# A change to a kernel

A Trainium2 kernel in raw Bass. Each change is traced through the code before it is run; then its result is given, and at the end why.

## The inputs

From the reference program:

~~~python
kernel_name = 'mk_gps_d1_gnn_r32_6d92fe'
~~~

The reference program's inputs, by name, type and shape:

~~~text
x: float32 [625, 1024]
src: int32 [10000]
dst: int32 [10000]
L0_gnn_W: float32 [4, 1024, 256]
L0_gnn_a_l: float32 [4, 256]
L0_gnn_a_r: float32 [4, 256]
L0_mix_w_qkv: float32 [1024, 3072]
L0_mix_w_o: float32 [1024, 1024]
L0_ffn_weight: float32 [1024, 1024]
L0_ffn_bias: float32 [1024]
~~~

## The kernel

This version passes the check below. Parts that the changes do not touch are left out, as marked.

~~~python
import concourse.bass as bass
from concourse import mybir
from contextlib import ExitStack
def gps_layer(nc, x, edges, a_lr, weights, ffn_weights, bias, out):
    f32, f32r, bf16 = mybir.dt.float32, mybir.dt.float32r, mybir.dt.bfloat16
    f16, i16, i32, fp8 = mybir.dt.float16, mybir.dt.int16, mybir.dt.int32, mybir.dt.float8e4
    ALU, ACT = mybir.AluOpType, mybir.ActivationFunctionType
    AX = mybir.AxisListType
    ds = bass.ds
    N, D = x.shape
    P = 125
    NT = N // P
    KT = D // 128
    HEADS, F = 4, 256
    CH = 512
    DK, PAIR = 64, 128
    NPAIR = D // PAIR
# ... lines 18 to 20 left out
    QUAD = 4
    assert NT * P == N and ET * P == E
    SPART = (N + 2) // 3
    NB = NT * 3
    UT = 2
    USLOTS = UT * 128
    UNITS = (E + NB * (USLOTS - 1)) // USLOTS
    TILES = UNITS * UT
    ULOAD = 4
    UPAD = (UNITS + ULOAD - 1) // ULOAD * ULOAD
    BATCH, TWO = 8, 2
    BG = BATCH // TWO
# ... lines 33 to 39 stand in the diff
    NEG = -1.0e38
    NEG_FLOOR = -4.0e37
    SLOPE, LN_EPS, DEN_EPS = 0.2, 1e-5, 1e-6
    Z_CH, KV_CH = 2, 4
    N1 = N // 2 // 2 * 2
# ... lines 45 to 51 stand in the diff
    with ctx:
        base = (nc.sbuf_base + 31) // 32 * 32
        AREA = 60480
        RAW, WHI, WLO = 126016, 134208, 142400
        KVO, CNT, MSK, ELB, GAT = 150592, 154752, 161024, 167296, 172320
        PHI, TERN, TMP, FRAW, IOTA, END = 174752, 184992, 193184, 203424, 207520, 208800
        ctx.enter_context(nc.sbuf_tensor("arena", [128, END], mybir.dt.uint8))
        def at(name, shape, dtype, offset):
            return nc.alloc_sbuf_tensor_at(name, shape, dtype, offset=base + offset)
        def sb(name, shape, dtype=f32):
            return ctx.enter_context(nc.sbuf_tensor(name, shape, dtype))
# ... lines 63 to 70 stand in the diff
        member = at("member", [P, NB * ET], f16, AREA + 2400)
        upto = at("upto", [P, 1 + NB * ET], f32, AREA + 4800)
        place = at("place", [P, NB, ET], f32, AREA + 9632)
        edge_t = at("edge_t", [P, 10, ET], f32, AREA + 14432)
        edge_i = at("edge_i", [P, 2, ET], i32, AREA + 17632)
        edge_v = at("edge_v", [P, ET], i16, AREA + 18272)
        edge_c = at("edge_c", [P, ET], f16, AREA + 18432)
        edge_p = at("edge_p", [P, ET], f16, AREA + 18592)
        row_tot = at("row_tot", [P, NB], f16, AREA + 18752)
        bucket = at("bucket", [P, 8, NB], f32, AREA + 18784)
        below = at("below", [P, P], f16, AREA + 19264)
        ones_h = at("ones_h", [P, P], f16, AREA + 19520)
        unit_b = at("unit_b", [P, UPAD, NB], f32, AREA + 19776)
        unit_t = at("unit_t", [P, 4, UPAD], f32, AREA + 23136)
# ... lines 85 to 98 stand in the diff
        wo_lo = at("wo_lo", [128, KT, D], f32r, AREA + 32768)
        w_raw = at("w_raw", [128, QUAD, CH], f32, RAW)
        w_hi = at("w_hi", [128, QUAD, CH], f32r, WHI)
        w_lo = at("w_lo", [128, QUAD, CH], f32r, WLO)
        tern = at("tern", [128, KT, D], fp8, TERN)
        kv_blocks = at("kv_blocks", [128, NPAIR, PAIR + 2], f32, KVO)
        counts = at("counts", [P, NT, N], i16, CNT)
        no_edge = at("no_edge", [P, NT, N], bf16, MSK)
        el_rows = at("el_rows", [P, 2, N], f32, ELB)
        q_t = at("q_t", [128, NPAIR, N], f32, CNT)
        score = at("score", [P, 2, N], f32, GAT)
        exp_a = at("exp_a", [P, N], f32, GAT + 5024)
        exp_b = at("exp_b", [P, N], f32, GAT + 7552)
        prob = at("prob", [P, 2, N], f32, GAT + 10080)
        pt_hi = at("pt_hi", [P, NT, P], f32r, GAT + 15104)
# ... lines 114 to 120 stand in the diff
        bias_sb = at("bias_sb", [P, D], f32, PHI)
        quant_t = at("quant_t", [128, 2, KT, 128], bf16, PHI + 4096)
        tmp = at("tmp", [P, NT, CH], f32, TMP)
        rows = at("rows", [P, 2, D], f32, TMP)
        ident = sb("ident", [128, 128])
        ident_bf = sb("ident_bf", [128, 128], bf16)
        ones = sb("ones", [128, 128])
        zeros = sb("zeros", [P, CH], f16)
        bn = sb("bn", [P, 4, 6])
        mv = sb("mv", [P, 2])
        ln = sb("ln", [P, NT, 9])
        elr = sb("elr", [P, NT, 2 * HEADS])
# ... lines 133 to 138 left out
        abs_sum = sb("abs_sum", [128, NU + 1])
        scales = sb("scales", [128, 8])
        ps = ctx.enter_context(nc.psum_tensor("ps", [128, 8, 512], f32))
        pt_ps = ps[:, 5:8, :].rearrange("p b (c q) -> p (b c) q", q=128)
        AGG = 7
        def sem(name):
            return ctx.enter_context(nc.semaphore(name))
# ... lines 146 to 154 left out
        routes, route_used = sem("routes"), sem("route_used")
# ... lines 156 to 158 left out
        bank_free = sem("bank_free")
# ... lines 160 to 167 left out
        proj_done = sem("proj_done")
        z_hi_ready, z_used = sem("z_hi_ready"), sem("z_used")
        el = sem("el")
# ... lines 171 to 192 left out
        PARTS = [(0, CH), (CH, D)]
        LAST_PARTS = [(0, CH), (CH, CH + CH // 2), (CH + CH // 2, D)]
        NUNIT = HEADS * NT
# ... lines 196 to 200 left out
        def row_ps(t, b):
            return ps[:, (5, 3, 1)[t % 3] + b, :].rearrange("p (c q) -> p c q", q=128)[:, :, :P]
        def stream_q(i):
            return RQ + i if i < QUAD else RQ + QUAD + 2 * (i - QUAD) + 1
        def stream_o(i):
            return RQ + QUAD + 2 * i if i < NU - QUAD else RQ + NU + i
        NSTREAM = RQ + 2 * NU
        EARLY = RQ + QUAD
        PB = [3, 3, 2]
# ... lines 210 to 213 left out
        def quant_bank(b):
            return ps[:, 6 + b, :256].bitcast(bf16)
        block = ctx.enter_context(nc.Block())
        @block.sync
        def _(sp):
# ... lines 219 to 228 left out
            def load_quad(q, z=False):
                for s in range(QUAD):
# ... lines 231 to 234 left out
                    sp.dma_start(w_raw[:, s, :], weights[ds(q * QUAD + s, 1)].rearrange("a p n -> p (a n)"))\
# ... lines 236 to 238 left out
            for lo, hi in CUTS:
                sp.dma_start(alr[lo:hi, :, :], bass.AP(a_lr.tensor, 0, [[0, hi - lo], [D, 2], [1, D]])).then_inc(alr_in, 16)
            QA = EARLY // QUAD + 1
            load_quad(1)
            for q in range(2, 2 + ZU // QUAD):
                load_quad(q, z=True)
            with sp.Fori(2 + ZU // QUAD, QA) as q:
# ... lines 246 to 249 left out
            with sp.Fori(QA, NSTREAM // QUAD) as q:
                load_quad(q)
                for s in range(2):
                    u = q * 2 + (s + 2 - 2 * QA)
                    sp.wait_ge(f_tern, u - 1)
                    sp.dma_start(f_raw[:, s, :], ffn_weights[ds(u, 1)].rearrange("a p n -> p (a n)"))\
                      .then_inc(f_in[s], 16)
            for u in range(2 + 2 * (NSTREAM // QUAD - QA), NU):
# ... lines 258 to 260 left out
            for lo, hi in CUTS:
                sp.dma_start(bias_sb[lo:hi, :], bass.AP(bias.tensor, 0, [[0, hi - lo], [1, D]])).then_inc(bias_in, 16)
# ... lines 263 to 269 left out
        def _(pool):
# ... lines 271 to 281 left out
            def lo_quad(q):
                for s in range(QUAD):
                    pool.wait_ge(w_hi_ready, q * QUAD + (s + 1))
                    pool.tensor_tensor(w_lo[:, s, :], w_raw[:, s, :], w_hi[:, s, :].bitcast(f32),
                                       ALU.subtract).then_inc(w_ready, 1)
            lo_quad(0)
            pool.memset(kv_blocks[:], 0.0).then_inc(kv_zero, 1)
            pool.wait_ge(w_lo_z, ZU)
            pool.sem_inc(w_ready, ZU)
            with pool.Fori(1 + ZU // QUAD, EARLY // QUAD) as q:
                lo_quad(q)
            def lo_q(i):
                pool.wait_ge(w_hi_ready, stream_q(i) + 1)
                pool.tensor_tensor(w_lo[:, i % QUAD, :], w_raw[:, stream_q(i) % QUAD, :],
                                   w_hi[:, i % QUAD, :].bitcast(f32), ALU.subtract).then_inc(w_ready, 1)
            def lo_o(i):
                c, k = i // KT, i % KT
                pool.wait_ge(w_hi_ready, stream_o(i) + 1)
                pool.tensor_tensor(wo_lo[:, k, c * CH:(c + 1) * CH], w_raw[:, stream_o(i) % QUAD, :],
                                   wo_hi[:, k, c * CH:(c + 1) * CH].bitcast(f32),
                                   ALU.subtract).then_inc(w_ready, 1)
            for i in range(NU):
                lo_o(i)
                if i + QUAD < NU:
                    lo_q(i + QUAD)
            pool.wait_ge(bias_in, 2 * 16)
            for t in range(NT):
                pool.wait_ge(centred_in, t + 1)
                for lo in range(0, D, D // 4):
                    sl = slice(lo, lo + D // 4)
                    pool.tensor_tensor(x_sb[:, t, sl], x_sb[:, t, sl], bias_sb[:, sl], ALU.add).then_inc(biased, 1)
        @block.scalar
        def _(act):
            def hi_unit(slot):
                act.activation(w_hi[:, slot, :], w_raw[:, slot, :], ACT.Copy).then_inc(w_hi_ready, 1)
# ... lines 317 to 325 left out
            def split_rows(t):
                for b in range(2):
                    act.wait_ge(row_t, 2 * t + b + 1)
                    act.activation(act_hi[:, 4 * b:4 * b + 4, t * P:(t + 1) * P], row_ps(t, b),
                                   ACT.Copy).then_inc(act_hi_in, 1)
            def abs_of(u):
                act.wait_ge(f_in[u % 2], 16 * (u // 2 + 1))
                act.activation(f_raw[:, u % 2, :], f_raw[:, u % 2, :], ACT.Abs,
                               accum_out=abs_sum[:, u:u + 1]).then_inc(f_abs, 1)
                if u + 2 < NU:
                    act.wait_ge(f_abs, u + 1)
                    act.dma_start(f_raw[:, u % 2, :], ffn_weights[u + 2]).then_inc(f_in[u % 2], 16)
# ... lines 338 to 350 left out
            row(3)
            split_rows(2)
            row(4)
            split_rows(3)
            split_rows(4)
            for u in range(QUAD):
                abs_of(u)
            def step_split(ci, k, q):
                s = k % QUAD
                act.wait_ge(raw_in[s], q * 16 + 16)
                if k < KT - 1:
                    act.wait_ge(w_used, ci * (KT - 1) + (k + 1))
# ... lines 363 to 389 stand in the diff
            for b in range(3):
                n = min(2, NT - 2 * b)
# ... lines 392 to 397 stand in the diff
                    act.wait_ge(k_ready, j * NT + (nt + 1))
                    act.activation(tmp[:, nt, :], ps[:P, nt, :], ACT.Copy).then_inc(bank_free, 1)
            def exp_k(j):
                for nt in range(NT):
                    act.wait_ge(k_min, j * NT + (nt + 1))
                    act.activation(k_sb[:, nt, :], k_sb[:, nt, :], ACT.Exp).then_inc(k_exp, 1)
            def exps_of(u, un):
                b = u % 2
                act.wait_ge(st, un * 6 + 6)
                act.wait_ge(pr, un * 2 + 1)
                act.activation(exp_a[:], score[:, b, :], ACT.Exp, bias=sm[:, u, 2:3]).then_inc(exps, 1)
                act.activation(exp_b[:], score[:, b, :], ACT.Exp, bias=sm[:, u, 3:4], scale=SLOPE).then_inc(exps, 1)
            with act.Fori(0, 2) as j:
                for g in range(2 * KT):
                    if g == EL_STEP + 1:
                        act.wait_ge(el_ps, j * 2 + 2)
                        for a in range(2):
                            act.activation(el_rows[:, a, :].rearrange("p (c q) -> p c q", q=P),
                                           pt_ps[:P, a * NT:(a + 1) * NT, :P], ACT.Copy).then_inc(el_free, 1)
                        exps_of(0, j * UPS)
                    if g in UNIT_STEPS:
# ... lines 419 to 421 left out
                        act.activation(pt_hi[:], pt_ps[:P, 0:NT, :P], ACT.Copy).then_inc(pt_hi_ready, 1)
# ... lines 423 to 426 left out
                    elif g == 2 * KT - 1:
                        for nt in range(NT):
                            act.wait_ge(proj_done, (j * 2 + (Z_CH + 1)) * NT + (nt + 1))
                            act.wait_ge(ones_v, 1)
                            act.wait_ge(kv_done, j * 2 + 1)
                            act.activation(v_sb[:, nt, :, :, 0:DK],
                                           ps[:P, nt, :].rearrange("p (r h f) -> p r h f", h=2, f=DK),
                                           ACT.Copy).then_inc(bank_free, 1)
                    ci = j * 2 + (Z_CH + g // KT)
                    step_split(ci, g % KT, ci * 2 + (g % KT // QUAD + 1))
                    if g == KT - 1:
                        exp_k(j)
            def hi_at(dst, pos):
                act.wait_ge(raw_in[pos % QUAD], 16 * (pos // QUAD + 1))
                act.activation(dst, w_raw[:, pos % QUAD, :], ACT.Copy).then_inc(w_hi_ready, 1)
            def hi_q(i):
                if i + QUAD < NU:
                    if i % 2 == 0:
                        act.wait_ge(w_used, (Z_CH + KV_CH) * (KT - 1) + i // 2 + 1)
# ... lines 446 to 452 left out
            def attn_hi_part(t, b):
                act.wait_ge(attn_t, 2 * t + b + 1)
                act.activation(act_hi[:, 4 * b:4 * b + 4, t * P:(t + 1) * P],
                               ps[:, 4 + b, :].rearrange("p (c q) -> p c q", q=128)[:, :, :P],
                               ACT.Copy).then_inc(attn_hi, 1)
            act.wait_ge(agg_done, NUNIT + 1)
            act.wait_ge(kv_done, 2 * 2 + 1)
            for i in range(NU):
                hi_at(wo_hi[:, i % KT, i // KT * CH:(i // KT + 1) * CH], stream_o(i))
                hi_q(i)
                if i == NU - 1:
# ... lines 464 to 478 left out
            def round_rows(t, h):
# ... lines 480 to 482 left out
                act.activation(quant_rows[:, t % 2, h * CH:(h + 1) * CH], rows[:, t % 2, h * CH:(h + 1) * CH],
                               ACT.Copy, bias=-MAGIC).then_inc(rounded, 1)
            def copy_quant_t(t, b):
# ... lines 486 to 488 left out
                act.activation(quant_t[:, t % 2, 4 * b:4 * b + 4, :P],
                               quant_bank(b).rearrange("p (c q) -> p c q", q=128)[:, :, :P],
                               ACT.Copy).then_inc(quant_ready, 1)
            act.wait_ge(ln_b, LNB * NT)
            act.activation(ident_bf[:], ident[:], ACT.Copy).then_inc(rounded, 1)
# ... lines 494 to 502 left out
        def _(dve):
            def rstd_step(i, c, signal, n, stride=1):
# ... lines 505 to 508 left out
                elif i == 1:
                    dve.tensor_scalar(c[:, 3:4], c[:, 2:3], c[:, 0:1], c[:, 2:3],
                                      ALU.mult, ALU.mult).then_inc(signal, 1)
                elif i == 2:
# ... lines 513 to 516 left out
            def buckets():
# ... lines 518 to 523 left out
                dve.tensor_scalar(edge_t[:, 2, :], edge_t[:, 0, :], MAGIC, MAGIC, ALU.add, ALU.subtract).then_inc(edge, 1)
                dve.tensor_scalar(edge_t[:, 3, :], edge_t[:, 1, :], MAGIC, MAGIC, ALU.add, ALU.subtract).then_inc(edge, 1)
# ... lines 526 to 540 left out
            def row_sums():
# ... lines 542 to 544 left out
                dve.tensor_tensor(row_tot[:], upto[:, ET::ET], upto[:, 0:NB * ET:ET], ALU.subtract).then_inc(masks, 1)
# ... lines 546 to 555 left out
            def places():
                before, total = ps[:P, 7, :NB], ps[:P, 7, NB:2 * NB]
# ... lines 558 to 561 left out
                dve.tensor_scalar(b[1], b[0], MAGIC, MAGIC, ALU.add, ALU.subtract).then_inc(ranked, 1)
                dve.wait_ge(ranked, 2)
                dve.tensor_tensor_scan(b[2], b[1], b[1], 0.0, ALU.add, ALU.max).then_inc(ranked, 1)
                dve.tensor_tensor(b[3], before, upto[:, 0:NB * ET:ET], ALU.subtract).then_inc(ranked, 1)
                dve.wait_ge(ranked, 4)
                dve.tensor_tensor(b[4], b[2], b[1], ALU.subtract).then_inc(ranked, 1)
# ... lines 568 to 583 left out
                dve.tensor_scalar(edge_c[:], edge_t[:, 1, :], MAGIC, MAGIC, ALU.add, ALU.subtract).then_inc(ranked, 1)
                dve.wait_ge(ranked, 12)
                dve.scalar_tensor_tensor(edge_p[:], edge_c[:], -128.0, edge_t[:, 0, :], ALU.mult, ALU.add).then_inc(ranked, 1)
            def unit_columns():
# ... lines 588 to 598 left out
                dve.tensor_scalar(u[3], u[1], MAGIC, MAGIC, ALU.add, ALU.subtract).then_inc(ranked, 1)
                dve.wait_ge(ranked, 19)
                dve.scalar_tensor_tensor(unit_col[:], u[3], float(512 - 2 * SPART), u[2], ALU.mult, ALU.add).then_inc(cols_ready, 1)
            def route_onehots(i):
                slot = i % RSLOTS
                if i >= RSLOTS:
                    dve.wait_ge(route_used, i - RSLOTS + 1)
                def of(t, n):
                    return t[:, BATCH * i:BATCH * (i + 1)].rearrange("p (g o t) -> p g o t", o=1, t=TWO).broadcast_to([P, BG, n, TWO])
                def counted(n):
                    return count_iota[:P, :n, :].rearrange("p (o n) t -> p o n t", o=1).broadcast_to([P, BG, n, TWO])
                dve.tensor_tensor(route_p[:, slot], counted(128), of(edge_p, 128), ALU.is_equal).then_inc(routes, 1)
                dve.tensor_tensor(route_c[:, slot], counted(TILES), of(edge_c, TILES), ALU.is_equal).then_inc(routes, 1)
                dve.wait_ge(routes, 3 * i + 2)
                dve.tensor_tensor(route_c[:, slot], route_c[:, slot], of(edge_v.bitcast(f16), TILES), ALU.mult).then_inc(routes, 1)
            def decode():
                dve.wait_ge(route_used, NROUTE)
                dve.tensor_copy(slot_v[:], ps[:, 7, :TILES]).then_inc(slots, 1)
# ... lines 617 to 621 left out
                dve.tensor_scalar(slot_d[:], slot_f[:, 1, :], MAGIC, MAGIC, ALU.add, ALU.subtract).then_inc(slots, 1)
# ... lines 623 to 625 left out
            def count_onehots(i):
                slot, g = i % OHSLOTS, min(BATCH, TILES - BATCH * i) // TWO
                if i >= OHSLOTS:
                    dve.wait_ge(oh_used, i - OHSLOTS + 1)
                def of(t, n):
                    return t[:, BATCH * i:BATCH * i + TWO * g].rearrange("p (g o t) -> p g o t", o=1, t=TWO).broadcast_to([128, g, n, TWO])
                def counted(n):
                    return count_iota[:, :n, :].rearrange("p (o n) t -> p o n t", o=1).broadcast_to([128, g, n, TWO])
                dve.tensor_tensor(onehot_d[slot][:, :g], counted(P), of(slot_d, P), ALU.is_equal).then_inc(oh_ready, 1)
                dve.tensor_tensor(onehot_s[slot][:, :g], counted(SPART), of(slot_s, SPART), ALU.is_equal).then_inc(oh_ready, 1)
            def statistics(t):
                dve.wait_ge(x_in[t], 2 * 16)
                for h in range(2):
                    dve.bn_stats(bn[:, h, :], x_sb[:, t, h * CH:(h + 1) * CH]).then_inc(ln_s, 1)
# ... lines 640 to 650 left out
            def split_lo(t):
                for b in range(2):
                    sl = (slice(None), slice(4 * b, 4 * b + 4), slice(t * P, (t + 1) * P))
                    dve.wait_ge(act_hi_in, 2 * t + b + 1)
                    dve.tensor_tensor(act_lo[sl], row_ps(t, b), act_hi[sl].bitcast(f32), ALU.subtract).then_inc(act_ready, 1)
            def weight_lo(n):
                dve.wait_ge(w_hi_ready, n + 1)
                dve.tensor_tensor(w_lo[:, n % QUAD, :], w_raw[:, n % QUAD, :], w_hi[:, n % QUAD, :].bitcast(f32),
                                  ALU.subtract).then_inc(w_lo_z, 1)
# ... lines 660 to 668 left out
            statistics(4)
            root(3)
            split_lo(1)
            root(4)
            split_lo(2)
            row_sums()
            split_lo(3)
            split_lo(4)
            codes()
            places()
            dve.wait_ge(row_t, 2 * NT)
            dve.sem_inc(z_used, NT)
# ... lines 681 to 702 stand in the diff
                            if a == 0 and side == 0:
                                dve.wait_ge(bank_free, c * NT + (nt + 1))
# ... lines 705 to 717 stand in the diff
                        dve.wait_ge(el_ps, a + 1)
                    col = 2 * j + a
                    dve.tensor_tensor(diag[:, a, :, :],
                                      ident[:P, :P].rearrange("p (a q) -> p a q", a=1).broadcast_to([P, NT, P]),
                                      elr[:, :, col:col + 1].broadcast_to([P, NT, P]), ALU.mult).then_inc(diag_ready, 1)
            def scale_of():
                dve.wait_ge(fs_ps, 1)
                dve.tensor_scalar(scales[:, 0:1], ps[:, 7, 0:1], 1.0 / (D * D), None, ALU.mult).then_inc(fscale, 1)
                dve.wait_ge(fscale, 2)
# ... lines 727 to 757 stand in the diff
            def phi_min(j, nt):
                dve.wait_ge(bank_free, (j * 2 + Z_CH) * NT + (nt + 1))
                dve.tensor_scalar(k_sb[:, nt, :], tmp[:, nt, :], 0.0, None, ALU.min).then_inc(k_min, 1)
            def phi_end(j, nt):
                dve.wait_ge(k_exp, j * NT + (nt + 1))
                dve.scalar_tensor_tensor(k_sb[:, nt, :], tmp[:, nt, :], 1.0, k_sb[:, nt, :],
                                         ALU.add, ALU.max).then_inc(k_ready, 1)
            def scores(u, j):
                a, dt = unit(u)
                un = j * UPS + u
                er = sm[:, u, 5:6]
                s0 = un * 6
                dve.tensor_scalar(er, elr[:, dt, ds(j * 2 + (HEADS + a), 1)], 0.0, None, ALU.add).then_inc(st, 1)
                dve.tensor_tensor_reduce(
                    out=score[:, u % 2, :], in0=no_edge[:, dt, :N],
                    in1=el_rows[:, a, :], scale=1.0, scalar=2 * NEG,
                    op0=ALU.add, op1=ALU.max, accum_out=sm[:, u, 0:1]).then_inc(st, 1)
# ... lines 775 to 780 left out
                dve.tensor_tensor(sm[:, u, 2:3], er, sm[:, u, 4:5], ALU.subtract).then_inc(st, 1)
                dve.scalar_tensor_tensor(sm[:, u, 3:4], er, SLOPE, sm[:, u, 4:5],
                                         ALU.mult, ALU.subtract).then_inc(st, 1)
            def probs(u, j):
# ... lines 785 to 789 left out
                dve.tensor_tensor_reduce(out=prob[:, u % 2, :], in0=exp_a[:], in1=counts[:, dt, :N], scale=1.0,
                                         scalar=0.0, op0=ALU.mult, op1=ALU.add,
                                         accum_out=ssum[:, u:u + 1]).then_inc(pr, 1)
            def take(u, j):
                un = j * UPS + u
                dve.wait_ge(pt_hi_ready, un + 1)
                dve.tensor_tensor(pt_lo[:], pt_ps[:P, 0:NT, :P], pt_hi[:].bitcast(f32),
                                  ALU.subtract).then_inc(pt_ready, 1)
            def add_gat(u, j):
                a, dt = unit(u)
                un = j * UPS + u
                dve.tensor_scalar(rsum[:, u:u + 1], ssum[:, u:u + 1], 1e-30, None, ALU.max).then_inc(rs, 1)
                dve.wait_ge(rs, un * 2 + 1)
                dve.reciprocal(rsum[:, u:u + 1], rsum[:, u:u + 1]).then_inc(rs, 1)
                dve.wait_ge(rs, un * 2 + 2)
                dve.wait_ge(agg_done, un + 2)
# ... lines 806 to 812 stand in the diff
                scores(1, j)
                probs(0, j)
                for u in range(UPS):
                    if u == PHI_UNIT:
                        for nt in range(NT):
                            phi_min(j, nt)
                    take(u, j)
                    if u + 2 < UPS:
                        scores(u + 2, j)
                    if u + 1 < UPS:
                        probs(u + 1, j)
# ... lines 824 to 829 stand in the diff
                    for h in range(2):
                        rws = slice(h * DK, (h + 1) * DK)
                        src = ps[rws, 5 + b, :2 * (DK + 1)].rearrange("p (r f) -> p r f", f=DK + 1)
                        dst = kv_blocks[rws, ds(j * HP + 2 * b, 2), :]
                        dve.tensor_copy(dst[:, :, h * DK:(h + 1) * DK], src[:, :, :DK]).then_inc(kv_free, 1)
                        dve.tensor_copy(dst[:, :, PAIR + h:PAIR + h + 1], src[:, :, DK:DK + 1]).then_inc(kv_free, 1)
            def ternary(u):
                b, c, k = u % 2, u // KT, u % KT
                dve.wait_ge(f_in[b], 16 * ((NU + u) // 2 + 1))
                if u >= 2:
                    dve.wait_ge(f_tern, u - 1)
                dve.tensor_scalar(above[:, b, :], f_raw[:, b, :], scales[:, 1:2], None, ALU.is_gt,
                                  saturate=False).then_inc(f_above, 1)
                dve.wait_ge(f_above, u + 1)
                dve.scalar_tensor_tensor(tern[:, k, c * CH:(c + 1) * CH], f_raw[:, b, :], scales[:, 2:3],
                                         above[:, b, :], ALU.is_lt, ALU.subtract,
                                         saturate=False).then_inc(f_tern, 1)
            def attention(t, parts):
                for b in parts:
                    dve.wait_ge(num_done, 3 * t + b + 1)
                    src, dv = num_of(b), den_of(t, b)
                    dve.tensor_scalar(dv, src[:, :, PAIR:PAIR + 2], DEN_EPS, None, ALU.add).then_inc(at_den, 1)
# ... lines 852 to 854 left out
                for b in parts:
# ... lines 856 to 858 left out
                    src, dv, n = num_of(b), den_of(t, b), PB[b]
                    dst = rows[:, t % 2, 3 * b * PAIR:(3 * b + n) * PAIR].rearrange("p (r f) -> p r f", f=PAIR)
                    for h in range(2):
                        dve.tensor_tensor(dst[:, :, h * DK:(h + 1) * DK], src[:, :, h * DK:(h + 1) * DK],
                                          dv[:, :, h:h + 1].broadcast_to([P, n, DK]), ALU.mult).then_inc(attn_ready, 1)
            def num_of(b):
                return ps[:P, 7 - b, :PB[b] * (PAIR + 2)].rearrange("p (r f) -> p r f", f=PAIR + 2)
            def den_of(t, b):
                return den[:, t % 2, 6 * b:6 * b + 2 * PB[b]].rearrange("p (r h) -> p r h", h=2)
            def attn_split(t, b):
                dve.wait_ge(attn_hi, 2 * t + b + 1)
                sl = (slice(None), slice(4 * b, 4 * b + 4), slice(t * P, (t + 1) * P))
                dve.tensor_tensor(act_lo[sl], ps[:, 4 + b, :].rearrange("p (c q) -> p c q", q=128)[:, :, :P],
                                  act_hi[sl].bitcast(f32), ALU.subtract).then_inc(attn_lo, 1)
            def q_ps(r, h):
                cols, kept = HALVES[h]
                return ps[:, 2 * (r % 2) + h, kept.start - cols.start:kept.stop - cols.start]
            for r in range(NPAIR):
# ... lines 877 to 882 left out
                elif r == 6:
# ... lines 884 to 898 left out
            def second_ln(t):
# ... lines 900 to 902 left out
                for i, (lo, hi) in enumerate(parts):
                    p = 2 * t + i
                    dve.wait_ge(wo_done, p + 1)
                    dve.tensor_tensor_reduce(out=x_sb[:, t, lo:hi], in0=ps[:P, part_bank(t, i), :hi - lo],
                                             in1=x_sb[:, t, lo:hi], scale=1.0, scalar=-3.0e38,
                                             op0=ALU.add, op1=ALU.max,
                                             accum_out=extremes[:, t, 2 * i:2 * i + 1]).then_inc(x1, 1)
# ... lines 910 to 919 left out
                dve.bn_aggr(mv[:], bn[:, :D // piece, :].rearrange("p a b -> p (a b)")).then_inc(ln_b, 1)
# ... lines 921 to 954 left out
            dve.reduce_max(scales[:P, 6:7], ps[:P, 4, :P], axis=AX.X).then_inc(gm, 1)
# ... lines 956 to 960 left out
            def quantise(t):
                for step, h in [(0, 0), (1, 0), (0, 1), (1, 1)] if t == 0 else [(0, 0), (0, 1), (1, 0), (1, 1)]:
                    half = slice(h * CH, (h + 1) * CH)
# ... lines 964 to 971 left out
            def finish(t):
                dve.wait_ge(biased, 4 * (t + 1))
                for i, (lo, hi) in enumerate(parts_of(t)):
                    dve.wait_ge(ffn_done, 2 * t + i + 1)
                    dve.scalar_tensor_tensor(x_sb[:, t, lo:hi], ps[:P, part_bank(t, i), :hi - lo],
# ... lines 977 to 991 left out
        def _(pe):
# ... lines 993 to 996 left out
            def keep_clock(n):
                for _ in range(n):
                    pe.matmul(ps[:P, 5, :], zeros[:, :P], zeros[:], start=True, stop=True)
# ... lines 1000 to 1008 left out
            def route(i):
                slot = i % RSLOTS
                pe.wait_ge(routes, 3 * i + 3)
                for j in range(BATCH):
                    g, t = j // TWO, j % TWO
                    last = pe.matmul(ps[:, 7, :TILES], route_p[:, slot, g, :, t], route_c[:, slot, g, :, t],
                                     start=i == 0 and j == 0, stop=i == NROUTE - 1 and j == BATCH - 1)
                last.then_inc(route_used, 1)
# ... lines 1017 to 1024 left out
            def first_steps(nt):
# ... lines 1026 to 1029 left out
                for k in range(QUAD):
                    last = three_pass(ps[:P, nt, :], (act_hi[:, k, rws], act_lo[:, k, rws]),
# ... lines 1032 to 1040 left out
            pe.matmul(ps[:P, 7, :NB], below[:], row_tot[:], start=True, stop=True)
            pe.matmul(ps[:P, 7, NB:2 * NB], ones_h[:], row_tot[:], start=True, stop=True).then_inc(totals, 1)
            for nt in range(2, NT):
                first_steps(nt)
            def step(ci, k, unit_no, slot):
                if isinstance(ci, int) and ci < Z_CH:
                    pe.wait_ge(w_lo_z, unit_no - QUAD)
                else:
                    pe.wait_ge(w_ready, unit_no)
                for nt in range(NT):
                    if k == 0:
                        pe.wait_ge(bank_free, (ci - 1) * NT + (nt + 1))
                        if not isinstance(ci, int):
                            pe.wait_ge(count_out, nt + 1)
                    rws = slice(nt * P, (nt + 1) * P)
                    last = three_pass(ps[:P, nt, :], (act_hi[:, k, rws], act_lo[:, k, rws]),
                                      (w_hi[:, slot, :], w_lo[:, slot, :]), k == 0, k == KT - 1)
                    if k == KT - 1:
                        last.then_inc(proj_done, 1)
                if k < KT - 1:
# ... lines 1061 to 1077 stand in the diff
                if k > 0:
                    unit_at += load_units(k - 1)
            flat = ps[:P].rearrange("p b n -> p (b n)")
            for b in (5, 6, 7, 0, 1, 2, 3, 4):
                if b == 7:
                    pe.wait_ge(fscale, 2)
                elif b < NT:
                    pe.wait_ge(bank_free, NT + b + 1)
                pe.matmul(ps[:P, b, :2 * SPART], zeros[:, :P], zeros[:, :2 * SPART], start=True, stop=False)
            for u in range(UNITS):
                if u % ULOAD == 0 and u // ULOAD >= KT - 1:
                    unit_at += load_units(u // ULOAD)
                for i in range(u * UT, (u + 1) * UT):
                    if i % BATCH == 0:
                        pe.wait_ge(oh_ready, 2 * (i // BATCH) + 2)
                    slot, g, t = i // BATCH % OHSLOTS, i % BATCH // TWO, i % TWO
                    last = pe.matmul(flat[:, ds(unit_at[u], SPART)], onehot_d[slot][:, g, :, t], onehot_s[slot][:, g, :, t],
# ... lines 1095 to 1098 left out
            for b in range(8):
                pe.matmul(ps[:P, b, :2], zeros[:, :P], zeros[:, :2], start=False, stop=True).then_inc(count_done, 1)
# ... lines 1101 to 1104 left out
            with pe.Fori(0, 2) as j:
                for g in range(2 * KT):
# ... lines 1107 to 1114 left out
                    ci = j * 2 + (Z_CH + g // KT)
                    step(ci, g % KT, ci * KT + (g % KT + 1), g % QUAD)
                    if g == EL_STEP:
                        pe.wait_ge(count_out, 8)
                        for a in range(2):
                            pe.wait_ge(diag_ready, j * 2 + (a + 1))
                            if a == 0:
                                pe.wait_ge(kv_free, j * 8 + 1)
                            else:
                                pe.wait_ge(agg_free, j * UPS + 1)
                                pe.wait_ge(fscale, 2)
                            for s in range(NT):
                                last = pe.matmul(pt_ps[:P, a * NT + s, :P], ones[:P, :P], diag[:, a, s, :],
                                                 start=True, stop=True)
                            last.then_inc(el_ps, 1)
# ... lines 1130 to 1139 stand in the diff
                for b in range(2):
                    for r in range(2):
                        pr_ = 2 * b + r
                        for nt in range(NT):
                            for h in range(2):
                                col = pr_ * PAIR + h * DK
                                last = pe.matmul(ps[h * DK:(h + 1) * DK, 5 + b, r * (DK + 1):(r + 1) * (DK + 1)],
                                                 k_sb[:, nt, col:col + DK], v_sb[:, nt, pr_, h, :],
                                                 start=nt == 0, stop=nt == NT - 1)
                    last.then_inc(kv_done, 1)
            def numerator(t, b):
                if t > 0 and b < 2:
                    pe.wait_ge(attn_ready, 6 * t)
                elif t > 0:
                    pe.wait_ge(attn_lo, 2 * t)
                for r in range(3 * b, 3 * b + PB[b]):
                    if t == 0:
                        pe.wait_ge(q_ready, 2 * r + 1)
                    elif t == 1 and r == 0:
                        pe.wait_ge(q_ready, 2 * NPAIR)
                    i = r - 3 * b
                    last = pe.matmul(ps[:P, 7 - b, i * (PAIR + 2):(i + 1) * (PAIR + 2)],
                                     q_t[:, r, t * P:(t + 1) * P], kv_blocks[:, r, :], start=True, stop=True)
                last.then_inc(num_done, 1)
            def attn_transposes(t, b):
# ... lines 1165 to 1167 left out
                for c in range(4):
                    last = pe.transpose(ps[:, 4 + b, c * 128:c * 128 + P],
                                        rows[:, t % 2, (4 * b + c) * 128:(4 * b + c + 1) * 128], ident[:P, :P])
                last.then_inc(attn_t, 1)
            for i in range(NU):
                r, slot = i // 2, i % QUAD
                pe.wait_ge(w_ready, stream_q(i) + 1)
                for c in range(4):
                    k = 4 * (i % 2) + c
                    blk = slice(c * 128, (c + 1) * 128)
                    for h, (cols, _) in enumerate(HALVES):
                        if k == 0 and r >= 2:
                            pe.wait_ge(q_ready, 2 * (r - 2) + h + 1)
                        last = three_pass(ps[:, 2 * (r % 2) + h, :cols.stop - cols.start],
                                          (w_hi[:, slot, blk], w_lo[:, slot, blk]),
                                          (act_hi[:, k, cols], act_lo[:, k, cols]), k == 0, k == KT - 1)
# ... lines 1184 to 1191 left out
                elif i == 12:
                    numerator(0, 1)
                elif i == 14:
                    attn_transposes(0, 0)
            def product(t, i, k0, k1):
                lo, hi = parts_of(t)[i]
                for k in range(k0, k1):
                    if t == 0:
                        pe.wait_ge(w_ready, stream_o(lo // CH * KT + k) + 1)
# ... lines 1201 to 1208 left out
                    last = three_pass(ps[:P, part_bank(t, i), :hi - lo], (act_hi[:, k, rws], act_lo[:, k, rws]),
# ... lines 1210 to 1240 left out
            pe.matmul(ps[:P, 4, :P], amax[:, NT - 1:NT].broadcast_to([P, P]), ident[:P, :P],
# ... lines 1242 to 1251 left out
            def ffn(t, i, k0, k1):
# ... lines 1253 to 1255 left out
                for k in range(k0, k1):
                    if k % H == 0:
                        pe.wait_ge(quant_ready, 2 * t + k // H + 1)
                    last = pe.matmul(ps[:P, part_bank(t, i), :hi - lo], quant_t[:, t % 2, k, :P],
# ... lines 1260 to 1264 left out
            pe.wait_ge(f_tern, NU)
# ... lines 1266 to 1280 left out
def _units(w):
    rows, cols = w.shape
    return w.reshape(rows // 128, 128, cols // 512, 512).transpose(2, 0, 1, 3).reshape(-1, 128, 512)
def _lay_out(src, dst, W, a_l, a_r, w_qkv, w_o, weight):
# ... lines 1285 to 1298 left out
    return {
        "edges": np.stack([src, dst]),
# ... lines 1301 to 1304 left out
def kernel(x, src, dst, L0_gnn_W, L0_gnn_a_l, L0_gnn_a_r, L0_mix_w_qkv, L0_mix_w_o, L0_ffn_weight, L0_ffn_bias):
# ... lines 1306 to 1309 left out
    arrays.update(_lay_out(*(np.asarray(a) for a in (src, dst, L0_gnn_W, L0_gnn_a_l, L0_gnn_a_r,
# ... lines 1311 to 1320 left out
~~~

## The check

Each version is built for the chip and then run in the instruction-level simulator with its race detector on. The run must end, and the outputs must be finite and agree with the reference within bounds. A version can fail by a data race, a semaphore race, a deadlock, NaN or inf, wrong values, a read of memory that it has not written, or a refusal by the build. The simulator fills memory that was never written with NaN and refuses most reads of bytes that still belong to an earlier tile.

## Change 1, to the kernel above

~~~diff
--- before.py
+++ after.py
@@ -33,7 +33,7 @@
     NROUTE = ET // BATCH
     NOH = (TILES + BATCH - 1) // BATCH
     RSLOTS = 4
-    OHSLOTS = 7
+    OHSLOTS = 10
     CODE0 = 1024
     assert CODE0 + P * SPART < 0x7C00 and 2 * SPART <= 512 and NT == 5 and ET % BATCH == 0
     MAGIC = 12582912.0
@@ -45,7 +45,7 @@
     HALVES = [(slice(0, N1), slice(0, N1)), (slice(N1 - N % 2, N), slice(N1, N))]
     ELS = 4
     RQ = (Z_CH + KV_CH) * KT
-    ZU = Z_CH * KT - QUAD
+    ZU = Z_CH * KT
     UPS = 2 * NT
     NU = D // CH * KT
     ctx = ExitStack()
@@ -63,8 +63,8 @@
         x_sb = at("x_sb", [P, NT, D], f32, 0)
         act_hi = at("act_hi", [128, KT, N], f32r, 20480)
         act_lo = at("act_lo", [128, KT, N], f32r, 40480)
-        z_hi = at("z_hi", [P, NT, D], f32r, AREA)
-        z_lo = at("z_lo", [P, NT, D], f32r, AREA + 20480)
+        z_parts = at("z_parts", [P, 4, NT, CH], f32r, AREA)
+        z_hi, z_lo = [z_parts[:, 0], z_parts[:, 3]], [z_parts[:, 1], z_parts[:, 2]]
         k_sb = at("k_sb", [P, NT, CH], f32, AREA + 40960)
         v_sb = at("v_sb", [P, NT, HP, 2, DK + 1], f32, AREA + 51200)
         bucket_iota = at("bucket_iota", [P, NB, ET], f16, AREA)
@@ -85,14 +85,14 @@
         route_p = at("route_p", [P, RSLOTS, BG, 128, TWO], f16, AREA + 24064)
         route_c = at("route_c", [P, RSLOTS, BG, TILES, TWO], f16, AREA + 32256)
         alr = at("alr", [P, 2, D], f32, TERN)
-        HOME = AREA + 61568
+        HOME = AREA + 61696
         count_iota = at("count_iota", [128, SPART, TWO], f16, HOME)
         unit_col = at("unit_col", [P, UPAD], i32, HOME + 1696)
         slot_v = at("slot_v", [128, TILES], f16, HOME + 1920)
         slot_f = at("slot_f", [128, 2, TILES], f32, HOME + 2144)
         slot_d = at("slot_d", [128, TILES], f16, HOME + 3008)
         slot_s = at("slot_s", [128, TILES], f16, HOME + 3232)
-        OH_AT = [AREA + 40960 + 5376 * i for i in range(3)] + [CNT + 5376 * i for i in range(3)] + [GAT + 4224]
+        OH_AT = [o + 5376 * i for o in (AREA + 30720, CNT) for i in range(5)]
         onehot_d = [at(f"onehot_d{i}", [128, BG, P, TWO], f16, o) for i, o in enumerate(OH_AT)]
         onehot_s = [at(f"onehot_s{i}", [128, BG, SPART, TWO], f16, o + 2016) for i, o in enumerate(OH_AT)]
         wo_hi = at("wo_hi", [128, KT, D], f32r, AREA)
@@ -114,7 +114,7 @@
         pt_lo = at("pt_lo", [P, NT, P], f32r, GAT + 17632)
         diag = at("diag", [P, 2, NT, P], f32, FRAW)
         quant_rows = at("quant_rows", [P, 2, D], bf16, AREA)
-        junk = at("junk", [P, ELS, F], f32, GAT)
+        junk = [at("junk", [P, ELS, F], f32, AREA + 30720 + 5 * 5376), at("junk_late", [P, ELS, F], f32, GAT + 5024)]
         centred = at("centred", [P, NT, D], f32, RAW)
         f_raw = at("f_raw", [128, 2, CH], f32, FRAW)
         above = at("above", [128, 2, CH], fp8, IOTA)
@@ -363,27 +363,37 @@
                 else:
                     act.wait_ge(proj_done, ci * NT + NT)
                 hi_unit(s)
-            for c in range(Z_CH):
-                for k in range(KT - 1):
-                    step_split(c, k, c * 2 + (k // QUAD + 1))
-                    if c == 0 and k == QUAD - 1:
-                        for u in range(QUAD, 2 * QUAD):
-                            abs_of(u)
-                    elif c == 0 and k >= QUAD:
-                        abs_of(2 * k)
-                        abs_of(2 * k + 1)
-                for nt in range(NT):
-                    act.wait_ge(proj_done, c * NT + (nt + 1))
-                    act.wait_ge(z_used, c * NT + (nt + 1))
-                    act.activation(tmp[:, nt, :], ps[:P, nt, :], ACT.Copy).then_inc(bank_free, 1)
-                step_split(c, KT - 1, c * 2 + 2)
-                if c == 0:
-                    abs_of(NU - 2)
-                    abs_of(NU - 1)
-                    act.wait_ge(route_used, NROUTE)
+            def split_z(c, sources):
                 for nt in range(NT):
                     act.wait_ge(bank_free, c * NT + (nt + 1))
-                    act.activation(z_hi[:, nt, c * CH:(c + 1) * CH], tmp[:, nt, :], ACT.Copy).then_inc(z_hi_ready, 1)
+                    act.activation(z_hi[c][:, nt, :], sources[:, nt, :], ACT.Copy).then_inc(z_hi_ready, 1)
+            for k in range(KT - 1):
+                step_split(0, k, k // QUAD + 1)
+                if k == QUAD - 1:
+                    for u in range(QUAD, 2 * QUAD):
+                        abs_of(u)
+                elif k in (QUAD, QUAD + 1):
+                    abs_of(2 * k)
+                    abs_of(2 * k + 1)
+            for nt in range(NT):
+                act.wait_ge(proj_done, nt + 1)
+                act.wait_ge(z_used, nt + 1)
+                act.activation(tmp[:, nt, :], ps[:P, nt, :], ACT.Copy).then_inc(bank_free, 1)
+            step_split(0, KT - 1, 2)
+            abs_of(NU - 4)
+            abs_of(NU - 3)
+            act.wait_ge(route_used, NROUTE)
+            split_z(0, tmp)
+            step_split(1, 0, 3)
+            abs_of(NU - 2)
+            abs_of(NU - 1)
+            for k in range(1, KT - 1):
+                step_split(1, k, 2 + (k // QUAD + 1))
+            z_late = z_lo[1].bitcast(f32)
+            for nt in range(NT):
+                act.wait_ge(proj_done, NT + (nt + 1))
+                act.activation(z_late[:, nt, :], ps[:P, nt, :], ACT.Copy).then_inc(bank_free, 1)
+            step_split(1, KT - 1, 4)
             act.wait_ge(count_done, 8)
             for nt in range(NT):
                 act.activation(counts[:, nt, :2 * SPART], ps[:P, nt, :2 * SPART], ACT.Copy).then_inc(count_out, 1)
@@ -392,6 +402,7 @@
                 act.activation(counts[:, 2 * b:2 * b + n, 2 * SPART:],
                                ps[:P, NT + b, :n * SPART].rearrange("p (n s) -> p n s", s=SPART)[:, :, :N - 2 * SPART],
                                ACT.Copy).then_inc(count_out, 1)
+            split_z(1, z_late)
             def copy_k(j):
                 for nt in range(NT):
                     act.wait_ge(proj_done, (j * 2 + Z_CH) * NT + (nt + 1))
@@ -681,22 +692,26 @@
             dve.wait_ge(edge, 15)
             dve.wait_ge(ranked, 13)
             dve.wait_ge(consts, 6)
-            route_onehots(0)
             weight_lo(4)
             weight_lo(5)
-            route_onehots(1)
+            route_onehots(0)
             weight_lo(6)
             weight_lo(7)
-            for n in range(8, 11):
-                route_onehots(2 * n - 14)
-                route_onehots(2 * n - 13)
-                weight_lo(n)
-            route_onehots(NROUTE - 2)
-            route_onehots(NROUTE - 1)
+            for i in range(1, 5):
+                route_onehots(i)
+            weight_lo(8)
+            route_onehots(5)
+            route_onehots(6)
+            weight_lo(9)
+            route_onehots(7)
+            weight_lo(10)
+            route_onehots(8)
+            route_onehots(9)
             unit_columns()
             weight_lo(11)
             decode()
             def take_z(c, tiles):
+                src = tmp if c == 0 else z_lo[1].bitcast(f32)
                 for nt in tiles:
                     for a in range(2):
                         for side in range(2):
@@ -705,13 +720,13 @@
                                 dve.wait_ge(el, (c * NT + nt) * ELS + 1)
                             col = side * HEADS + 2 * c + a
                             dve.scalar_tensor_tensor(
-                                out=junk[:, 2 * a + side, :], in0=tmp[:, nt, a * F:(a + 1) * F], scalar=1.0,
+                                out=junk[c if nt > 1 else 0][:, 2 * a + side, :], in0=src[:, nt, a * F:(a + 1) * F], scalar=1.0,
                                 in1=alr[:, side, c * CH + a * F:c * CH + (a + 1) * F], op0=ALU.mult, op1=ALU.mult,
                                 accum_out=elr[:, nt, col:col + 1]).then_inc(el, 1)
                     dve.wait_ge(el, (c * NT + nt) * ELS + (ELS + 1))
                     dve.wait_ge(z_hi_ready, c * NT + (nt + 1))
-                    dve.tensor_tensor(z_lo[:, nt, c * CH:(c + 1) * CH], tmp[:, nt, :],
-                                      z_hi[:, nt, c * CH:(c + 1) * CH].bitcast(f32), ALU.subtract).then_inc(z_used, 1)
+                    dve.tensor_tensor(z_lo[c][:, nt, :], src[:, nt, :], z_hi[c][:, nt, :].bitcast(f32),
+                                      ALU.subtract).then_inc(z_used, 1)
             def diagonals(j):
                 for a in range(2):
                     if j > 0:
@@ -727,31 +742,36 @@
                 dve.tensor_scalar(scales[:, 1:2], scales[:, 0:1], 0.5, None, ALU.mult).then_inc(fscale, 1)
                 dve.tensor_scalar(scales[:, 2:3], scales[:, 0:1], -0.5, None, ALU.mult).then_inc(fscale, 1)
                 dve.wait_ge(fscale, 4)
-            OH_A = OHSLOTS // 2
-            for i in range(OH_A):
+            for i in range(3):
                 count_onehots(i)
             weight_lo(12)
+            weight_lo(13)
+            count_onehots(3)
+            count_onehots(4)
+            weight_lo(14)
+            weight_lo(15)
             dve.wait_ge(f_abs, NU)
             dve.reduce_sum(abs_sum[:, NU:NU + 1], abs_sum[:, :NU], axis=AX.X).then_inc(fscale, 1)
-            weight_lo(13)
+            count_onehots(5)
+            count_onehots(6)
+            weight_lo(16)
+            count_onehots(7)
+            weight_lo(17)
+            count_onehots(8)
+            scale_of()
+            weight_lo(18)
+            count_onehots(9)
             dve.wait_ge(alr_in, 2 * 16)
             dve.sem_inc(el, 1)
             take_z(0, range(0, 2))
-            weight_lo(14)
-            take_z(0, range(2, 4))
-            weight_lo(15)
-            take_z(0, range(4, NT))
-            scale_of()
-            for i in range(OH_A, OHSLOTS):
-                count_onehots(i)
-            diagonals(0)
+            weight_lo(19)
             for i in range(OHSLOTS, NOH):
                 count_onehots(i)
-            take_z(1, range(NT))
-            dve.wait_ge(z_used, (1 + Z_CH) * NT)
-            diagonals(1)
+            take_z(0, range(2, NT))
+            diagonals(0)
             dve.wait_ge(count_out, 8)
             dve.tensor_scalar(no_edge[:], counts[:], 0.0, NEG, ALU.is_equal, ALU.mult).then_inc(up, 1)
+            take_z(1, range(0, 2))
             dve.sem_inc(k_ready, NT)
             dve.memset(v_sb[:, :, :, :, DK:DK + 1], 1.0).then_inc(ones_v, 1)
             dve.sem_inc(pr, 1)
@@ -806,7 +826,7 @@
                 cols = ds(j * 2 * F + a * F, F)
                 dve.scalar_tensor_tensor(x_sb[:, dt, cols], ps[:P, AGG, :F], rsum[:, u:u + 1],
                                          x_sb[:, dt, cols], ALU.mult, ALU.add).then_inc(agg_free, 1)
-            with dve.Fori(0, 2) as j:
+            for j in range(2):
                 dve.wait_ge(up, 1)
                 dve.wait_ge(el_free, j * 2 + 2)
                 scores(0, j)
@@ -824,6 +844,9 @@
                     if PHI_UNIT <= u < PHI_UNIT + NT:
                         phi_end(j, u - PHI_UNIT)
                     add_gat(u, j)
+                if j == 0:
+                    take_z(1, range(2, NT))
+                    diagonals(1)
                 for b in range(2):
                     dve.wait_ge(kv_done, j * 2 + (b + 2))
                     dve.wait_ge(kv_zero, 1)
@@ -1061,17 +1084,17 @@
                     last.then_inc(w_used, 1)
             for k in range(QUAD, KT):
                 step(0, k, k + 1, k % QUAD)
-                route(2 * (k - QUAD))
-                route(2 * (k - QUAD) + 1)
+                for i in range(max(2 * (k - QUAD) - 1, 0), 2 * (k - QUAD) + 1):
+                    route(i)
             unit_at = []
             for k in range(KT):
                 step(1, k, KT + k + 1, k % QUAD)
                 if k == 0:
-                    route(NROUTE - 2)
-                    route(NROUTE - 1)
+                    for i in range(NROUTE - 3, NROUTE):
+                        route(i)
                 elif k == 1:
                     pe.wait_ge(cols_ready, 1)
-                elif k == KT - 3:
+                elif k == KT - 2:
                     pe.wait_ge(fscale, 1)
                     pe.wait_ge(slots, 1)
                     pe.matmul(ps[:, 7, 0:1], ones[:], abs_sum[:, NU:NU + 1], start=True, stop=True).then_inc(fs_ps, 1)
@@ -1130,10 +1153,11 @@
                     if u is not None:
                         pe.wait_ge(pt_ready, un + 1)
                         pe.wait_ge(agg_free, un + 1)
-                        cols = ds(j * 2 * F + a * F, F)
                         for s in range(NT):
+                            high, low = [z_parts[:, i, s, a * F:(a + 1) * F].rearrange("p o f -> p (o f)")
+                                         for i in (ds(j * 3, 1), ds(j + 1, 1))]
                             last = three_pass(ps[:P, AGG, :F], (pt_hi[:, s, :], pt_lo[:, s, :]),
-                                              (z_hi[:, s, cols], z_lo[:, s, cols]), s == 0, s == NT - 1)
+                                              (high, low), s == 0, s == NT - 1)
                         last.then_inc(agg_done, 1)
                 pe.wait_ge(bank_free, (j * 2 + (Z_CH + 1)) * NT + NT)
                 pe.wait_ge(k_ready, j * NT + 2 * NT)
~~~

### Trace

1. The hunks, in order.
- `OHSLOTS` goes 7 → 10 and `ZU` 12 → 16.
- `z_hi`/`z_lo` become four dense chunks of `z_parts`.
- `HOME` moves by 128. `OH_AT` becomes five slots at AREA+30720 and five at CNT.
- `junk` becomes two buffers.
- ACT: the z loop is unrolled. Chunk 1 is copied into `z_lo[1]` as f32, and `split_z(1, …)` follows the counts.
- DVE: routes and `weight_lo` are reordered, and `take_z` reads `src`. `take_z(1, range(2, NT))` and `diagonals(1)` move behind the j=0 units, and the `z_used` wait goes.
- The DVE Fori becomes a Python loop.
- PE: routes are re-spread, `fs_ps` moves to KT-2, and `high`/`low` come from `z_parts`.

2. Constants. `edge_t` spans 3200 bytes = 10·ET·4, so ET=80, NROUTE=10 and E=10000. P=125 and NT=5 give N=625, NB=15, SPART=209, UNITS=54, TILES=108 and NOH=14. D=1024, KT=8, NU=16, RQ=48, EARLY=52.

3. `z_parts`: each part is 5·512·4 = 10240 bytes. Parts 0, 1, 2, 3 lie at AREA+0, 10240, 20480 and 30720, ending at 40960, where `k_sb` begins. PE takes `ds(j * 3, 1)` = 0, 3 for high and `ds(j + 1, 1)` = 1, 2 for low. These match `z_hi` = [0, 3] and `z_lo` = [1, 2].

4. One-hot slots. One is 2016 + 4·209·4 = 5360 ≤ 5376 bytes. Slots 0 to 4 end at AREA+57600. `junk` adds 4096, ending at AREA+61696 = `HOME`. `slot_s` ends at HOME+3448 = 125624, below RAW 126016. Slots 5 to 9 run from 154752 to 181632, below TERN 184992. Slots 0 and 1 cover `route_c`, but `decode()` waits `route_used` 10 first. The layout fits.

5. Are the z chunks written over live scratch? `z_hi[0]` is written after `act.wait_ge(route_used, NROUTE)`. `z_late` (AREA+20480 to 30720) covers `unit_t` and parts of `unit_b` and `route_p`. It needs `proj_done` 6 or more, and PE reached that chunk's end only after `cols_ready` and all routes. `z_hi[1]` lies over slots 0 and 1, and ACT waits `count_done` 8 first. Closed by those waits.

6. Does `ZU`=16 balance? DVE now does `weight_lo` 4..19, which is 16 increments of `w_lo_z`. Pool adds 16 to `w_ready`, and its Fori begins at quad 5, unit 20. SP loads quads 2..5 with z=True and continues at 6. No unit is missed or doubled.

7. Deadlock in the new order? PE routes 0 after k=4, then 1,2; 3,4; 5,6; then 7,8,9 after step(1,0): ten in all. DVE's route 4 needs `route_used` 1, given after step(0,4), which needs `w_lo_z` 1; DVE has given 4 by then. Route 9 needs `route_used` 6, given after step(0,7), which needs `w_lo_z` 4. Step(1,0) needs 5, from `weight_lo(8)`, which follows route 4.

`weight_lo(15)` needs ACT's step_split(1,3), behind abs_of(15), so `f_abs` 16 is reachable. `scale_of` waits `fs_ps`, given after step(1,6). That step needs `w_lo_z` 11, and PE's `fscale` 1 comes from the earlier `reduce_sum`. `weight_lo(19)` needs step(1,7), which nothing on DVE blocks. No cycle.

8. `junk` conflicts. `junk[0]` overlaps `v_sb` (AREA+51200 to 61600). `take_z(1, range(0, 2))` ends in a wait for all its `el` increments, and the memset follows. `junk_late` at GAT+5024 covers `exp_a` and part of `exp_b`. It is written after `probs(9, 0)`, which reads those on DVE. ACT's next exp waits on `st` from scores(0, 1), issued after the `el` waits. Closed.

9. Removed wait `dve.wait_ge(z_used, (1 + Z_CH) * NT)`. PE's aggregation for j=0 starts after `pt_ready`, which DVE gives long after its `z_lo[0]` writes. For j=1, `diagonals(1)` and the later units come behind `take_z(1, …)`. `diagonals(1)` waits `el_ps`, so the diag buffers are free. No removed wait leaves a hole here.

10. What does the moved `take_z(1, range(2, NT))` still read? Its `src` is `z_lo[1]`, intact until it is overwritten in place. `z_hi[1]` is behind `z_hi_ready`. Its other operand is `in1=alr[:, side, c * CH + a * F:c * CH + (a + 1) * F]`. Who else uses those bytes after `alr` is loaded?

`alr` sits at TERN = 184992, 8192 bytes, to 193184. With c=1 the read ranges are:
- side 0: 184992+2048 = 187040 to 189088
- side 1: 184992+4096+2048 = 191136 to 193184

Buffers of the unit loop:
- `prob` at GAT+10080 = 182400, 5000 bytes, to 187400
- `pt_hi` at GAT+15104 = 187424, 2500 bytes, to 189924
- `pt_lo` at GAT+17632 = 189952, 2500 bytes, to 192452

So `prob[:, 1, :]`'s tail and `pt_hi` cover nearly all of side 0's range, and `pt_lo` covers 191136 to 192452 of side 1.

11. Order of those accesses. In j=0, `probs(0, 0)`, `probs(1, 0)`, ACT's copy into `pt_hi` and `take`'s write of `pt_lo` all run for u = 0..9. Only after that loop does `if j == 0: take_z(1, range(2, NT))` run. In the old code every `take_z(1, …)` preceded the loop. `alr` has one printed load, before the units, and its address line is untouched. Nothing printed restores it.

12. Which result is hit? For nt = 2, 3, 4 the `accum_out=elr[:, nt, col]` with col = 2, 3, 6, 7 is a product of z with attention probabilities and residues instead of a_l and a_r. `diagonals(1)` and `scores(u, 1)` use those columns, so the logits of heads 2 and 3 change for 375 of 625 nodes. Every destination sees wrong source logits, and the sum added into `x_sb` is wrong.

13. Is it a race or a NaN first? ACT's last `pt_hi` write is ordered by `dve.wait_ge(pt_hi_ready, un + 1)`, and `prob` and `pt_lo` are DVE's own writes, with later DVE waits before the read. Every access is ordered, and the bytes have been written. The values are finite float32, and `scores` subtracts a maximum before exp. The detector has nothing to report.

14. Forecast. Layout, counts and ordering close. The clobbered `alr` is certain on every schedule, since both sides are in fixed order. The run should end with finite outputs whose heads 2 and 3 are wrong beyond the bounds.

Verdict before the run: it gives wrong values (chance of passing: 4 in 100).

### Result

The version read memory that it had not written, or went out of bounds.

~~~text
RuntimeError: Attempt to read data for sbuf tensor alr_72 (id: 30) accessed memory that's potentially conflicting with
  - prob_113 (line 60, 
~~~

## Trying a fix

Steps 10 and 11 found it: the message, cut after "line 60,", refuses a read of `alr` where `prob` wrote last, over 184992 to 187400. All dot products need `alr` before `probs(1, 0)`, `pt_hi` and `pt_lo`; 8192 free bytes for a move are not evident.

~~~diff
--- before.py
+++ after.py
@@ -772,5 +772,5 @@
             dve.wait_ge(count_out, 8)
             dve.tensor_scalar(no_edge[:], counts[:], 0.0, NEG, ALU.is_equal, ALU.mult).then_inc(up, 1)
-            take_z(1, range(0, 2))
+            take_z(1, range(NT))
             dve.sem_inc(k_ready, NT)
             dve.memset(v_sb[:, :, :, :, DK:DK + 1], 1.0).then_inc(ones_v, 1)
@@ -846,5 +846,4 @@
                     add_gat(u, j)
                 if j == 0:
-                    take_z(1, range(2, NT))
                     diagonals(1)
                 for b in range(2):
~~~

All chunk 1 reads of `alr` now precede the units. `count_out` 8 frees the one-hot bytes under `junk_late`, and the `el` waits precede `scores(0, 0)`, hence the exps. ACT's `split_z(1, z_late)` needs no later DVE work, so `z_hi_ready` 10 is reachable. The totals of `el` and `z_used` stay the same. The late `diagonals(1)` still waits for `el_ps`. The remaining risk is a second fault in the larger reordering, hidden until now. Chance of passing: 84 in 100.

The patched version passed the check.

The range 184992 to 187400 in the try is where the tiles `alr` and `prob` overlap; the refused read, with c=1 and side 0, meets `prob` only from 187040 to 187400. The pass confirms that the early `take_z(1, range(NT))` cures the refused read; the patched version was not run on a chip. It gives up the deferral for nt 2 to 4, more than `alr` requires: the `ALU.subtract` into `z_lo[1]` does not read it and could be split off and stay behind the units. `junk_late` alone is untested here. `diagonals(1)` stays late.

## Why change 1 failed

The check refuses most reads through one tile's name of bytes that another tile's writes now hold, even when those writes are ordered before them. In the kernel before the change, `take_z(1, range(NT))` ran wholly before the unit loop and so protected `alr`. By the code's own addresses, a chip would also compute `elr` columns 2, 3, 6 and 7 for nt 2 to 4 from overwritten operands.

The trace in hindsight. Steps 10 to 12 hold and reach the cause. The false step is to conclude from step 13's "Every access is ordered, and the bytes have been written" that nothing stops the run, which step 14 states as "The run should end with finite outputs". It weighed races, unwritten bytes and NaN, although the check also "refuses most reads of bytes that still belong to an earlier tile". That refusal comes at the first moved read, before any output can be compared.

Step 9 closes the removed `z_used` wait with PE's wait for `pt_ready`, which DVE gives after its `z_lo[0]` writes. The patched version does not put the `z_used` wait back either, and its pass does not settle the chip.

To carry over. When a change moves a read of a tile past writes to overlapping tiles at fixed offsets, compare the byte ranges. Where they meet, and nothing has rewritten those bytes through the read tile before the read, forecast for most reads the checker's refusal at the read ahead of the wrong values, even if every access is ordered.
